# A change to a kernel

A Trainium2 kernel in raw Bass. Each change is traced through the code before it is run; then its result is given, and at the end why.

## The inputs

The reference program's inputs, by name, type and shape:

~~~text
L0_attn_x: float32 [4, 256, 256]
L0_attn_Wq: float32 [256, 256]
L0_attn_Wk: float32 [256, 128]
L0_attn_Wv: float32 [256, 128]
L0_attn_Wo: float32 [256, 256]
L0_attn_lam_q1: float32 [8]
L0_attn_lam_k1: float32 [8]
L0_attn_lam_q2: float32 [8]
L0_attn_lam_k2: float32 [8]
L0_attn_g: float32 [16]
L0_ffn_router_w: float32 [8, 256]
L0_ffn_gate_up_proj: float32 [8, 256, 1024]
L0_ffn_down_proj: float32 [8, 512, 256]
L0_ffn_shared_gate_w: float32 [256, 512]
L0_ffn_shared_up_w: float32 [256, 512]
L0_ffn_shared_down_w: float32 [512, 256]
~~~

## The kernel

This version passes the check below. Parts that the changes do not touch are left out, as marked.

~~~python
from contextlib import ExitStack
import math
import concourse.bass as bass
from concourse import mybir
ALU = mybir.AluOpType
ACT = mybir.ActivationFunctionType
AX_X = mybir.AxisListType.X
F32 = mybir.dt.float32
F32R = mybir.dt.float32r
BF16 = mybir.dt.bfloat16
I32 = mybir.dt.int32
U32 = mybir.dt.uint32
P = 128
BATCH, SEQ, DIM = 4, 256, 256
TILES = BATCH * SEQ // P
HALVES = SEQ // P
KC = DIM // P
EXPERTS, INNER = 8, 512
SHARED = EXPERTS
FC = INNER // P
ROUTED_MAX = TILES + EXPERTS - 1
ROUTED_SLOTS = ROUTED_MAX + 1
HEADS, KV_HEADS = 16, 8
QSUB, KSUB = 2 * HEADS, 2 * KV_HEADS
HD = DIM // HEADS // 2
VD = 2 * HD
SLOT = 32
GROUPS = QSUB // 4
SPAN = 3 * P
LN_EPS, RMS_EPS = 1e-5, 1e-6
LAMBDA_INIT = 0.8 - 0.6 * math.exp(-0.3 * 12)
ALL_GROUPS = BATCH * GROUPS
LAG_B, LAG_PV, LAG_DIF, LAG_SUM, AHEAD = 2, 3, 4, 5, 3
FIRST = 5
RING, RING_T = 8, 4
SET_OF = {("A", 0): 0, ("A", 1): 1, ("B", 0): 0, ("B", 1): 2}
ROWS_A, ROWS_B = 3 * HD, 3 * HD + 2
TURNS = TILES // 2
LESS = (0, 1, TILES, TILES + 1)
N_CONST = 16
N_SMALL, N_LATE = 3, 5 + P // VD
WARM_UP = 4
QK_LIMIT = 2.0 ** 60
N_QKV = DIM + 2 * KV_HEADS * VD
def bass_macaron(nc, x_in, wq, wk, wv, wo, lam_q1, lam_k1, lam_q2, lam_k2, g, router_t, gate_up,
                 down, sh_gate, sh_up, sh_down, ident_in, tables_in, rope_in, out):
    x_rows = x_in.rearrange("b (i p) d -> (b i p) d", p=P)
    out_rows = out.rearrange("b (i p) d -> (b i p) d", p=P)
    with ExitStack() as ctx:
        def sb(name, shape, dt=F32):
            return ctx.enter_context(nc.sbuf_tensor(name, shape, dt))
        def sem(name):
            return ctx.enter_context(nc.semaphore(name))
        w_gu = sb("w_gu", [P, EXPERTS + 1, KC, 2 * INNER])
# ... lines 55 to 57 left out
        w_rt = sb("w_rt", [P, KC, EXPERTS])
        ident = sb("ident", [P, P])
        tables = sb("tables", [P, 4, P], BF16)
        ident_b, mask_ts, mask_st, before = (tables[:, n, :] for n in range(4))
        ones_b = sb("ones_b", [P, P], BF16)
        rope = sb("rope", [P, HALVES, 2, HD])
        iota8 = sb("iota8", [P, EXPERTS])
        steps = sb("steps", [P, ROUTED_MAX + 1])
        steps_128 = sb("steps_128", [P, TILES])
        ones8 = sb("ones8", [P, EXPERTS])
        minus_half = sb("minus_half", [P, 1])
# ... lines 69 to 76 left out
        moved = sb("moved", [P, TILES, DIM])
        stats = sb("stats", [P, TILES, 6])
        mean_var = sb("mean_var", [P, TILES, 2])
        var_eps = sb("var_eps", [P, TILES])
        rstd = sb("rstd", [P, TILES])
# ... lines 82 to 95 left out
        pos_u = sb("pos_u", [P, TILES], U32)
# ... lines 97 to 112 left out
        v_all = sb("v_all", [P, TILES, KV_HEADS * VD])
        v_pad = sb("v_pad", [P, RING, HALVES, SLOT])
        probs = sb("probs", [P, 4, 2, SPAN])
        qk_in = work[:, 0:2, 0:SPAN].rearrange("p a (n d) -> p a n d", d=HD)
        rot_cos = probs[:, 0:2, 0, :].rearrange("p a (n d) -> p a n d", d=HD)
        rot_sin = probs[:, 0:2, 1, :].rearrange("p a (n d) -> p a n d", d=HD)
        q_pad = sb("q_pad", [P, RING, HALVES, 4, SLOT], F32R)
        k_pad = sb("k_pad", [P, RING_T, HALVES, 4, SLOT], F32R)
        ident_r = sb("ident_r", [P, P], F32R)
        qk_t = sb("qk_t", [P, RING_T, 2, SEQ], F32R)
        qm_t = sb("qm_t", [P, 2, SEQ], F32R)
        blk_max = sb("blk_max", [P, 4 * RING_T, 4])
        neg_max = sb("neg_max", [P, HALVES, 4 * RING_T])
        o_t = x_t[:].rearrange("p c t -> p (c t)")
        o_inv = sb("o_inv", [P, HALVES, 4])
        o_sc = sb("o_sc", [P, 2, HALVES, 4, VD])
        o_sq = sb("o_sq", [P, 2, HALVES, 2, VD])
        o_ms = sb("o_ms", [P, TILES * HEADS])
        o_me = sb("o_me", [P, TILES * HEADS])
        o_rs = sb("o_rs", [P, TILES * HEADS])
        attn = moved
        ps = ctx.enter_context(nc.psum_tensor("ps", [P, 8, 512], F32))
        B_GATE, B_UP, B_HT, B_XT, B_Y, B_LOGIT, B_RANK, B_COUNT = range(8)
        B_TURN = (B_HT, B_XT)
        B_MISC, B_O = 6, 7
        slots = nc.dram_tensor("slots", (ROUTED_SLOTS * P, DIM), F32).ap()
        s_x = [sem(f"x_loaded_{f}") for f in range(TURNS)]
        s_gathered = [sem(f"gathered_{j}") for j in range(TILES)]
        s_small = sem("small_loaded")
        s_late = sem("attention_vectors_loaded")
        s_wsh = sem("shared_weights_loaded")
        s_wex = sem("expert_weights_loaded")
        s_watt = sem("attention_weights_loaded")
        s_tables = sem("tables_ready")
        s_const = sem("pool_constants")
        s_zero = sem("slots_zeroed")
        s_lam = sem("lambda_steps")
        s_lame = sem("lambda_exps")
        s_dve = sem("dve_chain")
        s_pool = sem("pool_chain")
        s_stat = sem("ln_stats")
        s_mv = sem("ln_mean_var")
        s_rstd = sem("ln_rstd")
        s_xn = sem("xn_ready")
        s_turn = sem("tiles_turned")
# ... lines 158 to 160 left out
        s_qkv = sem("qkv_done")
        s_clamp = sem("qk_clamped")
        s_vall = sem("v_copied")
        s_cos = sem("cos_parts")
        s_sin = sem("sin_parts")
        s_rot = sem("qk_rotated")
        s_hi = sem("qk_high_parts")
# ... lines 168 to 178 left out
        s_exp = sem("exp_done")
# ... lines 180 to 199 left out
        class Chain:
            def __init__(self, eng, s, base=0, passed=None):
                self.eng, self.s, self.base, self.passed, self.n = eng, s, base, passed, 0
            def step(self, ins):
                self.n += 1
                ins.then_inc(self.s, 1)
                self.eng.wait_ge(self.s, self.base + self.n)
                if self.passed is not None:
                    self.eng.sem_inc(self.passed, 1)
        def one(t, j):
            return t[:, bass.ds(j, 1), :].rearrange("p a d -> p (a d)")
        def rows_of(t, b, g, cols):
            return t[:, bass.ds((b + g // GROUPS) * HALVES, HALVES), cols]
        def attention_steps(eng, step, before_loop=None, after_scores=None):
            for u in range(FIRST):
                step(0, u)
            if before_loop is not None:
                before_loop()
            with eng.Fori(0, BATCH - 1) as b:
                for u in range(FIRST, FIRST + GROUPS):
                    step(b, u)
            for u in range(FIRST + (BATCH - 1) * GROUPS, ALL_GROUPS + LAG_SUM):
                step(0, u)
                if u == ALL_GROUPS + LAG_B - 1 and after_scores is not None:
                    after_scores()
        def tile_count(eng, less=0):
            at = LESS.index(less)
            return eng.value_load(n_tiles[0:1, at:at + 1], min_val=2 * TILES - less,
                                  max_val=TILES + ROUTED_MAX - less)
        @block.sync
        def _(sp):
            sp.dma_start(ident[:], ident_in).then_inc(s_small, 16)
            for f in range(TURNS):
                sp.dma_start(x_res[:, 2 * f:2 * f + 2, :], x_rows[2 * f * P:2 * (f + 1) * P, :]
                             .rearrange("(j p) d -> p j d", p=P)).then_inc(s_x[f], 16)
            sp.dma_start(w_rt[:], router_t.rearrange("(c p) e -> p c e", p=P)).then_inc(s_small, 16)
            sp.dma_start(work[:, 0, :], tables_in.rearrange("p n m -> p (n m)")).then_inc(s_small, 16)
            sp.wait_ge(s_const, 1)
            sp.wait_ge(s_wsh, 16 * 3)
            sp.dma_start(slots.rearrange("(i p) d -> p i d", p=P),
                         zero_row[:].unsqueeze(1).to_broadcast([P, ROUTED_SLOTS, DIM]))\
                .then_inc(s_zero, 16)
            for e in range(EXPERTS):
                sp.dma_start(w_gu[:, e], gate_up[e].rearrange("(c p) f -> p c f", p=P))\
                    .then_inc(s_wex, 16)
                sp.dma_start(w_dn[:, e], down[e].rearrange("(c p) d -> p c d", p=P))\
                    .then_inc(s_wex, 16)
            for w, at in ((wq, 0), (wk, DIM), (wv, DIM + KV_HEADS * VD)):
                sp.dma_start(w_qkv[:, :, at:at + w.shape[1]], w.rearrange("(c p) n -> p c n", p=P))\
                    .then_inc(s_watt, 16)
            sp.dma_start(w_o[:], wo.rearrange("(c p) n -> p c n", p=P)).then_inc(s_watt, 16)
            sp.dma_start(rope[:], rope_in.rearrange("(i p) a d -> p i a d", p=P)).then_inc(s_late, 16)
            for n, v in enumerate((lam_q1, lam_k1, lam_q2, lam_k2)):
                sp.dma_start(lam_in[:, n, :], v.rearrange("(a d) -> a d", a=1).to_broadcast([P, HD]))\
                    .then_inc(s_late, 16)
            for h in range(P // VD):
                sp.dma_start(g_col[h * VD:(h + 1) * VD, :], g.rearrange("(d a) -> d a", a=1))\
                    .then_inc(s_late, 16)
            for k in range(2):
                s = ffn[k]
                sp.wait_ge(s["scattered"], 16 * TILES)
                sp.wait_ge(s["plan_ready"], 2)
                routed, last = tile_count(sp, TILES), tile_count(sp, TILES + 1)
                sp.dma_start(x_tile[:], slots[0:P, :]).then_inc(s["tile_loaded"], 16)
                sp.wait_ge(s["tile_turned"], 1)
                sp.dma_start(x_tile[:], slots[P:2 * P, :]).then_inc(s["tile_loaded"], 16)
                with sp.Fori(1, routed) as r:
                    sp.wait_ge(s["tile_turned"], r + 1)
                    sp.dma_start(x_tile[:], slots[bass.ds((r + 1) * P, P), :])\
                        .then_inc(s["tile_loaded"], 16)
                    sp.wait_ge(s["y_ready"], r + TILES)
                    sp.dma_start(slots[bass.ds((r - 1) * P, P), :], y_tile[:])\
                        .then_inc(s["y_stored"], 16)
                sp.wait_ge(s["y_ready"], routed + TILES)
                sp.dma_start(slots[bass.ds(last * P, P), :], y_tile[:])\
                    .then_inc(s["y_stored"], 16)
            with sp.Fori(0, TILES) as j:
                sp.wait_ge(s_res, 2 * TILES + j + 1)
                sp.dma_start(out_rows[bass.ds(j * P, P), :], one(x_res, j)).then_inc(s_out, 16)
            sp.wait_ge(s_out, 16 * TILES)
        @block.gpsimd
        def _(pool):
            chain = Chain(pool, s_pool)
            pool.memset(zero_row[:], 0.0).then_inc(s_const, 1)
            pool.memset(ones_b[:], 1.0).then_inc(s_const, 1)
            pool.memset(ones8[:], 1.0).then_inc(s_const, 1)
            pool.memset(minus_half[:], -0.5).then_inc(s_const, 1)
            pool.iota(iota8[:], [[1, EXPERTS]], base=-EXPERTS, channel_multiplier=0,
                      allow_small_or_imprecise_dtypes=True).then_inc(s_const, 1)
            pool.iota(steps[:], [[1, ROUTED_MAX + 1]], base=0, channel_multiplier=0,
                      allow_small_or_imprecise_dtypes=True).then_inc(s_const, 1)
            pool.iota(steps_128[:], [[P, TILES]], base=0, channel_multiplier=0,
                      allow_small_or_imprecise_dtypes=True).then_inc(s_const, 1)
            pool.memset(blk_max[:, :, 0:1], 3e38).then_inc(s_const, 1)
            for at, less in enumerate(LESS):
                pool.memset(n_base[:, at:at + 1], float(TILES - less)).then_inc(s_const, 1)
            pool.memset(k_pad[:].bitcast(F32), 1.0).then_inc(s_const, 1)
            pool.memset(q_pad[:].bitcast(F32), 0.0).then_inc(s_const, 1)
            pool.memset(v_pad[:], 0.0).then_inc(s_const, 1)
            pool.wait_ge(s_const, N_CONST - 1)
            pool.memset(v_pad[:, :, :, VD:VD + 1], 1.0).then_inc(s_const, 1)
            pool.wait_ge(s_const, N_CONST)
            def loop_wait(s, value):
                pool.wait_ge(s, value)
                pool.sem_inc(s_passed, 1)
            def rstds(n):
                for j in range(TILES):
                    pool.wait_ge(s_mv, n * TILES + j + 1)
                    chain.step(pool.tensor_scalar(var_eps[:, j:j + 1], mean_var[:, j, 1:2], LN_EPS, None,
                                                  ALU.add))
                    pool.tensor_tensor(rstd[:, j:j + 1], var_eps[:, j:j + 1], minus_half[:], ALU.pow)\
                        .then_inc(s_rstd, 1)
            def route(k):
                s = ffn[k]
                pool.wait_ge(s["score_ready"], 1)
                for j in range(TILES):
                    pool.tensor_tensor(moved[:, j, :], xn[:, j, :],
                                       score[:, j:j + 1].to_broadcast([P, DIM]), ALU.mult)\
                        .then_inc(s["scaled_ready"], 1)
                pool.wait_ge(s["pos_ready"], 1)
                pool.wait_ge(s["scaled_ready"], TILES)
                if k == 0:
                    pool.wait_ge(s_zero, 16)
                for j in range(TILES):
                    pool.indirect_dma_start(
                        out=slots, out_offset=bass.IndirectOffsetOnAxis(ap=pos_u[:, j:j + 1], axis=0),
                        in_=moved[:, j, :], in_offset=None).then_inc(s["scattered"], 16)
                pool.wait_ge(s["plan_ready"], 2)
                routed = tile_count(pool, TILES)
                pool.wait_ge(s["scattered"], 16 * TILES)
                loop_wait(s["y_stored"], routed * 16)
                for j in range(TILES):
                    pool.indirect_dma_start(
                        out=moved[:, j, :], out_offset=None, in_=slots,
                        in_offset=bass.IndirectOffsetOnAxis(ap=pos_u[:, j:j + 1], axis=0))\
                        .then_inc(s_gathered[j], 16)
            def rotary():
                pool.wait_ge(s_late, 16 * N_LATE)
                low, high = slice(0, HD // 2), slice(HD // 2, HD)
                for j in range(TILES):
                    sin = rope[:, j % HALVES, 1:2, :]
                    pool.wait_ge(s_clamp, j + 1)
                    if j >= 2:
                        pool.wait_ge(s_rot, 2 * (j - 1))
                    for to, frm in ((low, high), (high, low)):
                        pool.tensor_tensor(rot_sin[:, j % 2, :, to], qk_in[:, j % 2, :, frm],
                                           sin[:, :, to].to_broadcast([P, QSUB + KSUB, HD // 2]),
                                           ALU.mult).then_inc(s_sin, 1)
            def split(b, g):
                r = g % RING
                qd = slice(4 * (g % GROUPS) * HD, (4 * (g % GROUPS) + 4) * HD)
                q = rows_of(xn, b, g, qd).rearrange("p i (n d) -> p i n d", d=HD)
                k = rows_of(k_all, b, g, qd).rearrange("p i (n d) -> p i n d", d=HD)
                if g >= RING:
                    loop_wait(s_pv, b * GROUPS + g - RING + 1)
                vd = slice(g % GROUPS * VD, (g % GROUPS + 1) * VD)
                pool.tensor_copy(v_pad[:, r, :, 0:VD], rows_of(v_all, b, g, vd)).then_inc(s_hi, 1)
                for at in (0, 2):
                    pool.tensor_copy(q_pad[:, r, :, :, at * HD:(at + 1) * HD], q).then_inc(s_hi, 1)
                for at in (0, 1):
                    pool.tensor_copy(k_pad[:, g % RING_T, :, :, at * HD:(at + 1) * HD], k).then_inc(s_hi, 1)
                loop_wait(s_hi, (b * GROUPS + g + 1) * 5)
                pool.tensor_tensor(q_pad[:, r, :, :, HD:2 * HD], q,
                                   q_pad[:, r, :, :, 0:HD].bitcast(F32), ALU.subtract).then_inc(s_pad, 1)
                pool.tensor_tensor(k_pad[:, g % RING_T, :, :, 2 * HD:3 * HD], k,
                                   k_pad[:, g % RING_T, :, :, 0:HD].bitcast(F32), ALU.subtract).then_inc(s_pad, 1)
            def split_max(b, g):
                r, m = g % RING, slice(4 * (g % RING_T), 4 * (g % RING_T) + 4)
                loop_wait(s_row, b * GROUPS + g + 1)
                pool.tensor_copy(q_pad[:, r, :, :, ROWS_A], neg_max[:, :, m]).then_inc(s_neghi, 1)
                pool.wait_ge(s_neghi, b * GROUPS + g + 1)
                pool.tensor_tensor(q_pad[:, r, :, :, ROWS_A + 1], neg_max[:, :, m],
                                   q_pad[:, r, :, :, ROWS_A].bitcast(F32), ALU.subtract)\
                    .then_inc(s_neg, 1)
            def difference(b, g):
                hd = slice(2 * (g % GROUPS) * VD, (2 * (g % GROUPS) + 2) * VD)
                o = rows_of(attn, b, g, hd).rearrange("p i (n d) -> p i n d", d=VD)
                pair = o_sc[:, g % 2].rearrange("p i (n two) d -> p i n two d", two=2)
                loop_wait(s_scaled, b * GROUPS + g + 1)
                pool.tensor_tensor(o, pair[:, :, :, 0, :], pair[:, :, :, 1, :], ALU.add)\
                    .then_inc(s_dif, 1)
                loop_wait(s_dif, b * GROUPS + g + 1)
                pool.tensor_tensor(o_sq[:, g % 2], o, o, ALU.mult).then_inc(s_sq, 1)
            def attention(b, u):
                if 0 <= u - LAG_DIF < ALL_GROUPS:
                    difference(b, u - LAG_DIF)
                if u + AHEAD < ALL_GROUPS:
                    split(b, u + AHEAD)
                if u < ALL_GROUPS:
                    split_max(b, u)
            rstds(0)
            route(0)
            rstds(1)
            rotary()
            pool.wait_ge(s_rot, 2 * TILES)
            for g in range(AHEAD):
                split(0, g)
            attention_steps(pool, attention)
            rstds(2)
            route(1)
        @block.vector
        def _(dve):
            chain = Chain(dve, s_dve)
            def layernorm(n, arrive):
                for u in range(TILES + 4):
                    if u < TILES:
                        arrive(u)
                    j = u - 1
                    if 0 <= j < TILES:
                        if n > 0:
                            dve.wait_ge(s_res, n * TILES + j + 1 - TILES)
                        dve.bn_stats(stats[:, j, :], x_res[:, j, :]).then_inc(s_stat, 1)
                    j = u - 2
                    if 0 <= j < TILES:
                        dve.wait_ge(s_stat, n * TILES + j + 1)
                        dve.bn_aggr(mean_var[:, j, :], stats[:, j, :]).then_inc(s_mv, 1)
                    j = u - 4
                    if 0 <= j < TILES:
                        dve.wait_ge(s_rstd, n * TILES + j + 1)
                        dve.tensor_scalar(xn[:, j, :], x_res[:, j, :], mean_var[:, j, 0:1],
                                          rstd[:, j:j + 1], ALU.subtract, ALU.mult).then_inc(s_xn, 1)
            def loaded(j):
                if j % 2 == 0:
                    dve.wait_ge(s_x[j // 2], 16)
            def add_routed(k):
                def arrive(j):
                    dve.wait_ge(s_gathered[j], 16 * (k + 1))
                    dve.scalar_tensor_tensor(x_res[:, j, :], moved[:, j, :], 0.5, x_res[:, j, :],
                                             ALU.mult, ALU.add).then_inc(s_res, 1)
                return arrive
            def add_projected(j):
                dve.wait_ge(s_proj, j + 1)
                dve.tensor_tensor(x_res[:, j, :], x_res[:, j, :], ps[:, j % 2, 0:DIM], ALU.add)\
                    .then_inc(s_res, 1)
# ... lines 434 to 448 left out
            def plan(k):
# ... lines 450 to 463 left out
                chain.step(dve.tensor_reduce(pos[:], place2, AX_X, ALU.add))
                dve.tensor_copy(pos_u[:], pos[:]).then_inc(s["pos_ready"], 1)
                wide = [P, ROUTED_MAX + 1, EXPERTS]
                chain.step(dve.tensor_tensor(past, e_end[:].unsqueeze(1).to_broadcast(wide),
# ... lines 468 to 471 left out
                dve.tensor_scalar(n_tiles[:], n_base[:], e_end[:, EXPERTS - 1:EXPERTS], None,
                                  ALU.add).then_inc(s["plan_ready"], 1)
            def experts(k):
                s = ffn[k]
                def shared_x(i, x):
                    dve.wait_ge(s["gate_up_done"], i)
                    dve.tensor_copy(x_t[:].rearrange("p c t -> p (c t)"), x).then_inc(s["tile_t_ready"], 1)
                def turned(i):
                    dve.wait_ge(s["tile_turned"], i - (TILES - 1))
                    dve.wait_ge(s["gate_up_done"], i)
                    dve.tensor_copy(x_t[:], ps[:, B_XT, 0:DIM].rearrange("p (c t) -> p c t", t=P))\
                        .then_inc(s["tile_t_ready"], 1)
                def hidden(i):
                    dve.wait_ge(s["silu_done"], i + 1)
                    dve.wait_ge(s["hidden_turned"], i)
                    dve.tensor_tensor(hid, act_g, ps[:, B_UP, :], ALU.mult)\
                        .then_inc(s["hidden_ready"], 1)
                def add_shared(i, x):
                    dve.wait_ge(s["y_done"], i + 1)
                    dve.scalar_tensor_tensor(x, ps[:, B_Y, 0:DIM], 0.5, x, ALU.mult, ALU.add)\
                        .then_inc(s["y_ready"], 1)
                def copy_routed(i):
                    dve.wait_ge(s["y_done"], i + 1)
                    dve.tensor_copy(y_tile[:], ps[:, B_Y, 0:DIM]).then_inc(s["y_ready"], 1)
                dve.wait_ge(s_turned, (1, 4)[k] * TURNS)
                xs = xn_t[:].rearrange("p t c m -> p t (c m)")
                dve.tensor_copy(x_t[:].rearrange("p c t -> p (c t)"), xs[:, 0, :])\
                    .then_inc(s["tile_t_ready"], 1)
                shared_x(1, xs[:, 1, :])
                hidden(0)
                choose(k)
                shared_x(2, xs[:, 2, :])
                hidden(1)
                add_shared(0, x_res[:, 0, :])
                plan(k)
                with dve.Fori(2, TILES - 1) as i:
                    shared_x(i + 1, one(xs, i + 1))
                    hidden(i)
                    add_shared(i - 1, one(x_res, i - 1))
                turned(TILES)
                hidden(TILES - 1)
                add_shared(TILES - 2, x_res[:, TILES - 2, :])
                turned(TILES + 1)
                hidden(TILES)
                add_shared(TILES - 1, x_res[:, TILES - 1, :])
                n = tile_count(dve)
                turned(TILES + 2)
                hidden(TILES + 1)
                copy_routed(TILES)
                with dve.Fori(TILES + 2, n) as i:
                    turned(i + 1)
                    hidden(i)
                    dve.wait_ge(s["y_stored"], (i - (TILES + 1)) * 16)
                    copy_routed(i - 1)
                dve.wait_ge(s["y_stored"], tile_count(dve, TILES + 1) * 16)
                dve.wait_ge(s["y_done"], n)
                dve.tensor_copy(y_tile[:], ps[:, B_Y, 0:DIM]).then_inc(s["y_ready"], 1)
            def rotary():
                def add(j):
                    dve.wait_ge(s_cos, j + 1)
                    dve.wait_ge(s_sin, 2 * (j + 1))
                    dve.tensor_tensor(q_all[:, j], rot_cos[:, j % 2, 0:QSUB], rot_sin[:, j % 2, 0:QSUB],
                                      ALU.add).then_inc(s_rot, 1)
                    twice = [P, KSUB, 2, HD]
                    dve.tensor_tensor(k_all[:, j].rearrange("p (n u d) -> p n u d", u=2, d=HD),
                                      rot_cos[:, j % 2, QSUB:].unsqueeze(2).to_broadcast(twice),
                                      rot_sin[:, j % 2, QSUB:].unsqueeze(2).to_broadcast(twice),
                                      ALU.add).then_inc(s_rot, 1)
                for j in range(TILES):
                    dve.wait_ge(s_qkv, j + 1)
                    if j >= 2:
                        dve.wait_ge(s_sin, 2 * (j - 1))
                    dve.tensor_scalar(qk_in[:, j % 2].rearrange("p n d -> p (n d)"), ps[:, j % 2, 0:SPAN],
                                      QK_LIMIT, -QK_LIMIT, ALU.min, ALU.max).then_inc(s_clamp, 1)
                    if j >= 1:
                        add(j - 1)
                    dve.wait_ge(s_clamp, j + 1)
                    dve.tensor_tensor(rot_cos[:, j % 2], qk_in[:, j % 2],
                                      rope[:, j % HALVES, 0:1, :].to_broadcast([P, QSUB + KSUB, HD]),
                                      ALU.mult).then_inc(s_cos, 1)
                add(TILES - 1)
            def row_max(b, g):
# ... lines 554 to 564 left out
            def scale(b, g):
                o = ps[:, B_O, SEQ:2 * SEQ].rearrange("p (i r d) -> p i r d", i=HALVES, d=SLOT)
                dve.wait_ge(s_ot, b * GROUPS + g + 1)
                dve.reciprocal(o_inv[:], o[:, :, :, VD]).then_inc(s_inv, 1)
                dve.wait_ge(s_inv, (b * GROUPS + g) * 2 + 1)
                odd = o_inv[:].rearrange("p i (n two) -> p i n two", two=2)[:, :, :, 1]
                dve.tensor_scalar(odd, odd, neg_lam[:], None, ALU.mult).then_inc(s_inv, 1)
                if g >= 2:
                    dve.wait_ge(s_dif, b * GROUPS + g - 1)
# ... lines 574 to 577 left out
            def sum_squares(b, g):
                dve.wait_ge(s_sq, b * GROUPS + g + 1)
                o = o_ms[:].rearrange("p (t n) -> p t n", n=HEADS)
                dve.tensor_reduce(rows_of(o, b, g, slice(2 * (g % GROUPS), 2 * (g % GROUPS) + 2)),
                                  o_sq[:, g % 2], AX_X, ALU.add).then_inc(s_ms, 1)
            def attention(b, u):
                if u < ALL_GROUPS:
                    row_max(b, u)
                if 0 <= u - LAG_SUM < ALL_GROUPS:
                    sum_squares(b, u - LAG_SUM)
                if 0 <= u - LAG_PV < ALL_GROUPS:
                    scale(b, u - LAG_PV)
            def normalise(part):
                tiles = (range(0, TILES - HALVES), range(TILES - HALVES, TILES))[part]
                n = slice(tiles[0] * HEADS, (tiles[-1] + 1) * HEADS)
                dve.wait_ge(s_ms, (tiles[-1] + 1) * GROUPS // HALVES)
                dve.tensor_scalar(o_me[:, n], o_ms[:, n], 1.0 / VD, RMS_EPS, ALU.mult, ALU.add)\
                    .then_inc(s_mean, 1)
                dve.wait_ge(s_root, part + 1)
                chain.step(dve.reciprocal(o_rs[:, n], o_me[:, n]))
                for j in tiles:
                    o = attn[:, j, :].rearrange("p (n d) -> p n d", d=VD)
                    dve.tensor_tensor(o, o, o_rs[:, j * HEADS:(j + 1) * HEADS].unsqueeze(2)
                                      .to_broadcast([P, HEADS, VD]), ALU.mult).then_inc(s_attn, 1)
            dve.memset(tile_expert[:, 0:TILES], SHARED).then_inc(s_dve, 1)
            chain.n += 1
            dve.wait_ge(s_const, N_CONST)
            dve.wait_ge(s_small, 16 * N_SMALL)
            dve.tensor_copy(tables[:].rearrange("p n m -> p (n m)"), work[:, 0, :]).then_inc(s_tables, 1)
            dve.tensor_copy(ident_r[:], ident[:]).then_inc(s_tables, 1)
            layernorm(0, loaded)
            experts(0)
            dve.wait_ge(s_late, 16 * N_LATE)
            pairs = lam_in[:].rearrange("p (n two) d -> p n two d", two=2)
            chain.step(dve.tensor_tensor(lam_pr[:], pairs[:, :, 0, :], pairs[:, :, 1, :], ALU.mult))
            dve.tensor_reduce(lam_s[:], lam_pr[:], AX_X, ALU.add).then_inc(s_lam, 1)
            dve.wait_ge(s_watt, 16 * 4)
            dve.tensor_scalar(w_o[:], w_o[:], g_col[:], 1.0 - LAMBDA_INIT, ALU.mult, ALU.mult)\
                .then_inc(s_wo, 1)
            dve.wait_ge(s_lame, 1)
            chain.step(dve.scalar_tensor_tensor(neg_lam[:], lam_e[:, 1:2], -LAMBDA_INIT, lam_e[:, 0:1],
                                                ALU.add, ALU.subtract))
            layernorm(1, add_routed(0))
            rotary()
            attention_steps(dve, attention, after_scores=lambda: normalise(0))
            normalise(1)
            layernorm(2, add_projected)
            experts(1)
            for j in range(TILES):
                add_routed(1)(j)
        @block.scalar
        def _(act):
# ... lines 630 to 635 left out
            def turned(n, fills=range(TURNS)):
                for f in fills:
                    act.wait_ge(s_turn, n * TURNS + f + 1)
                    act.activation(xn_t[:, 2 * f:2 * f + 2].rearrange("p a c t -> p (a c t)"),
                                   ps[:, B_TURN[f % 2], :], ACT.Copy).then_inc(s_turned, 1)
            def experts(k):
                s = ffn[k]
                def tile(i):
                    act.wait_ge(s["gate_up_done"], i + 1)
                    act.wait_ge(s["hidden_ready"], i)
                    act.activation(act_g, ps[:, B_GATE, :], ACT.Silu).then_inc(s["silu_done"], 1)
                    act.wait_ge(s["hidden_turned"], i + 1)
                    act.wait_ge(s["y_done"], i)
                    act.activation(hid_t.rearrange("p c t -> p (c t)"), ps[:, B_HT, :], ACT.Copy)\
                        .then_inc(s["hidden_t_ready"], 1)
                tile(0)
                act.wait_ge(s["top_ready"], 1)
                act.activation(score[:], top[:], ACT.Sigmoid).then_inc(s["score_ready"], 1)
                tile(1)
                with act.Fori(2, TILES) as i:
                    tile(i)
                act.wait_ge(s["plan_ready"], 2)
                n = tile_count(act)
                with act.Fori(TILES, n) as i:
                    tile(i)
            def copy_v():
                for j in range(TILES):
                    act.wait_ge(s_clamp, j + 1)
                    act.activation(v_all[:, j, :],
                                   ps[:, j % 2, SPAN:N_QKV],
                                   ACT.Copy).then_inc(s_vall, 1)
            def roots(part):
                n = (slice(0, (TILES - HALVES) * HEADS), slice((TILES - HALVES) * HEADS, None))[part]
                act.wait_ge(s_mean, part + 1)
                act.activation(o_me[:, n], o_me[:, n], ACT.Sqrt).then_inc(s_root, 1)
            def copy_qk(b, g):
                act.wait_ge(s_fill, b * GROUPS + g + 1)
                act.activation(qk_t[:, g % RING_T].rearrange("p a t -> p (a t)"), ps[:, B_MISC, :], ACT.Copy)\
                    .then_inc(s_filc, 1)
            def copy_qm(b, g):
                act.wait_ge(s_qm, b * GROUPS + g + 1)
                act.activation(qm_t[:, g % 2, :], ps[:, B_MISC, 0:SEQ], ACT.Copy).then_inc(s_qmc, 1)
            def copy_o(b, g):
                act.wait_ge(s_pv, b * GROUPS + g + 1)
                act.activation(o_t, ps[:, B_O, 0:SEQ], ACT.Copy).then_inc(s_oc, 1)
            def exponentials(b, g):
                for h in range(2):
                    st = SET_OF["B", h]
                    act.wait_ge(s_bscore, (b * GROUPS + g) * 2 + h + 1)
                    act.activation(probs[:, (2 * g + h) % 4], ps[:, 2 * st:2 * st + 2, 0:SPAN],
                                   ACT.Exp, scale=HD ** -0.5).then_inc(s_exp, 1)
            def attention(b, u):
                if 0 <= u - LAG_B < ALL_GROUPS:
                    copy_qm(b, u - LAG_B)
# ... lines 690 to 702 left out
            copy_qk(0, 1)
            attention_steps(act, attention, after_scores=lambda: roots(0))
            turned(2, range(TURNS - 1))
            roots(1)
# ... lines 707 to 710 left out
        def _(pe):
            def turn(n, src, ready, fills=range(TURNS)):
                for f in fills:
                    ready(f)
                    if n * TURNS + f >= 2:
                        pe.wait_ge(s_turned, n * TURNS + f - 1)
                    for m in range(2 * KC):
                        j, c = 2 * f + m // KC, m % KC
                        ins = pe.transpose(ps[:, B_TURN[f % 2], m * P:(m + 1) * P],
                                           src[:, j, c * P:(c + 1) * P], ident[:])
                    ins.then_inc(s_turn, 1)
            def ln_ready(n):
                return lambda f: pe.wait_ge(s_xn, n * TILES + 2 * f + 2)
            def logits(k):
                s = ffn[k]
                for j in range(TILES):
                    for c in range(KC):
                        ins = pe.matmul(ps[:, B_LOGIT, j * EXPERTS:(j + 1) * EXPERTS], xn_t[:, j, c, :],
                                        w_rt[:, c, :], start=(c == 0), stop=(c == KC - 1))
                ins.then_inc(s["logits_done"], 1)
            def ranks(k):
                s = ffn[k]
                pe.wait_ge(s["onehot_ready"], 1)
                for d in range(TILES):
                    pe.matmul(ps[:, B_RANK, d * EXPERTS:TILES * EXPERTS], before if d == 0 else ones_b[:],
                              onehot_b[:, 0:TILES - d].rearrange("p t e -> p (t e)"),
                              start=(d == 0), stop=(d == TILES - 1), skip_group_check=True)
                for j in range(TILES):
                    ins = pe.matmul(ps[:, B_COUNT, 0:EXPERTS], ones_b[:], onehot_b[:, j, :],
                                    start=(j == 0), stop=(j == TILES - 1))
                ins.then_inc(s["ranks_done"], 1)
            def experts(k):
                s = ffn[k]
                def turn_x(i):
                    pe.wait_ge(s["tile_loaded"], (i - (TILES - 1)) * 16)
                    pe.wait_ge(s["tile_t_ready"], i)
                    for c in range(KC):
                        ins = pe.transpose(ps[:, B_XT, c * P:(c + 1) * P], x_tile[:, c * P:(c + 1) * P],
                                           ident[:])
                    ins.then_inc(s["tile_turned"], 1)
                def gate_up_of(i, w):
# ... lines 752 to 758 left out
                def turn_hidden(i):
                    pe.wait_ge(s["hidden_ready"], i + 1)
                    pe.wait_ge(s["hidden_t_ready"], i)
                    for c in range(FC):
                        ins = pe.transpose(ps[:, B_HT, c * P:(c + 1) * P], hid[:, c * P:(c + 1) * P],
                                           ident[:])
                    ins.then_inc(s["hidden_turned"], 1)
                def down_of(i, w):
                    pe.wait_ge(s["hidden_t_ready"], i + 1)
                    pe.wait_ge(s["y_ready"], i)
                    for c in range(FC):
                        ins = pe.matmul(ps[:, B_Y, 0:DIM], hid_t[:, c, :], w(c),
                                        start=(c == 0), stop=(c == FC - 1))
                    ins.then_inc(s["y_done"], 1)
                def shared_gu(c, h):
                    return w_gu[:, SHARED, c, h * INNER:(h + 1) * INNER]
                def shared_dn(c):
                    return w_dn[:, SHARED, c, :]
                def gu(e):
                    return lambda c, h: w_gu[:, bass.ds(e, 1), c, h * INNER:(h + 1) * INNER]\
                        .rearrange("p a n -> p (a n)")
                def dn(e):
                    return lambda c: w_dn[:, bass.ds(e, 1), c, :].rearrange("p a n -> p (a n)")
# ... lines 782 to 816 left out
            def qkv():
                pe.wait_ge(s_watt, 16 * 4)
                for j in range(TILES):
                    pe.wait_ge(s_turned, TURNS + j // 2 + 1)
                    if j >= 2:
                        pe.wait_ge(s_vall, j - 1)
                    for c in range(KC):
                        ins = pe.matmul(ps[:, j % 2, :], xn_t[:, j, c, :], w_qkv[:, c, :],
                                        start=(c == 0), stop=(c == KC - 1))
                    ins.then_inc(s_qkv, 1)
            def scores(b, kind, g, h):
                st = SET_OF[kind, h]
                mask = mask_ts if kind == "A" else mask_st
                for m in range(2):
                    bank = ps[:, 2 * st + m, :]
                    pe.matmul(bank.rearrange("p (a c) -> p a c", a=2)[:, :, 0:P], ident_b,
                              mask.unsqueeze(1).to_broadcast([P, 2, P]), start=True, stop=False,
                              skip_group_check=True)
                for part in range(2):
                    for m in range(2):
                        r = SLOT * (2 * h + m)
                        bank = ps[:, 2 * st + m, :]
                        if kind == "A":
                            rows = slice(r, r + ROWS_A)
                            w = qk_t[rows, g % RING_T, 0, part * P:(part + 1) * P]
                            x = qk_t[rows, g % RING_T, 1, 0:(part + 1) * P]
                            o = bank[:, 0:P] if part == 0 else bank[:, P:SPAN]
                        else:
                            rows = slice(r, r + ROWS_B)
                            w = qk_t[rows, g % RING_T, 1, part * P:(part + 1) * P]
                            x = qm_t[rows, g % 2, part * P:SEQ]
                            o = bank[:, 0:SEQ] if part == 0 else bank[:, SEQ:SPAN]
                        ins = pe.matmul(o, w, x, start=False, stop=True, skip_group_check=True)
                ins.then_inc(s_ascore if kind == "A" else s_bscore, 1)
            def turn_pads(g, keys):
                for i in range(HALVES):
                    pad = k_pad[:, g % RING_T, i] if keys else q_pad[:, g % RING, i]
                    w = pad.rearrange("p n s -> p (n s)")
                    at = (HALVES * keys + i) * P
                    ins = pe.matmul(ps[:, B_MISC, at:at + P], w, ident_r[:], start=True, stop=True,
                                    skip_group_check=True)
                return ins
            def turn_qk(b, g):
                pe.wait_ge(s_pad, (b * GROUPS + g + 1) * 2)
                if g >= 1:
                    pe.wait_ge(s_filc, b * GROUPS + g)
                turn_pads(g, 0)
                turn_pads(g, 1).then_inc(s_fill, 1)
            def p_v(b, g):
                pe.wait_ge(s_exp, (b * GROUPS + g) * 2 + 2)
                if g >= 1:
                    pe.wait_ge(s_scaled, b * GROUPS + g)
                for i in range(HALVES):
                    for r in range(4):
                        pr = probs[:, (2 * g + r // 2) % 4, r % 2, :]
# ... lines 872 to 875 left out
            def turn_o(b, g):
                pe.wait_ge(s_oc, b * GROUPS + g + 1)
                for i in range(HALVES):
                    ins = pe.transpose(ps[:, B_O, SEQ + i * P:SEQ + (i + 1) * P], o_t[:, i * P:(i + 1) * P],
                                       ident[:])
                ins.then_inc(s_ot, 1)
            def attention(b, u):
                g_b, g_pv = u - LAG_B, u - LAG_PV
                with_b, with_pv = 0 <= g_b < ALL_GROUPS, 0 <= g_pv < ALL_GROUPS
                if u < ALL_GROUPS:
                    pe.wait_ge(s_filc, b * GROUPS + u + 1)
                    if g_b >= 1:
                        pe.wait_ge(s_exp, (b * GROUPS + g_b) * 2 - 1)
                    elif u >= 1:
                        pe.wait_ge(s_max, 2 * u - 1)
                    scores(b, "A", u, 0)
                    if u >= 1:
                        pe.wait_ge(s_max, (b * GROUPS + u) * 2)
                    scores(b, "A", u, 1)
                if with_b:
                    pe.wait_ge(s_neg, b * GROUPS + g_b + 1)
                    if u + 1 < ALL_GROUPS:
                        pe.wait_ge(s_filc, b * GROUPS + u + 2)
                    turn_pads(g_b, 0).then_inc(s_qm, 1)
                if with_pv:
                    p_v(b, g_pv)
                if with_b:
                    pe.wait_ge(s_qmc, b * GROUPS + g_b + 1)
                    if u < ALL_GROUPS:
                        pe.wait_ge(s_max, (b * GROUPS + u) * 2 + 1)
                    else:
                        pe.wait_ge(s_exp, (b * GROUPS + g_b) * 2 - 1)
                    scores(b, "B", g_b, 0)
                if with_pv:
                    turn_o(b, g_pv)
                if with_b:
                    if g_b >= 1:
                        pe.wait_ge(s_exp, (b * GROUPS + g_b) * 2)
                    scores(b, "B", g_b, 1)
                if u + 2 < ALL_GROUPS:
                    turn_qk(b, u + 2)
            def full_clock():
                pe.wait_ge(s_exp, (FIRST - LAG_B) * 2 - 1)
                for _ in range(WARM_UP):
                    pe.matmul(ps[:, 2 * SET_OF["A", 0], :], ident[:], w_gu[:, SHARED, 0, 0:INNER],
                              start=True, stop=True)
            def turn_attn(fills):
                turn(2, attn, lambda f: pe.wait_ge(s_attn, 2 * f + 2), fills)
            def project(tiles):
                pe.wait_ge(s_wo, 1)
                for j in tiles:
                    pe.wait_ge(s_turned, 2 * TURNS + j // 2 + 1)
                    if j >= 2:
                        pe.wait_ge(s_res, TILES + j - 1)
                    for c in range(KC):
                        ins = pe.matmul(ps[:, j % 2, 0:DIM], xn_t[:, j, c, :], w_o[:, c, :],
                                        start=(c == 0), stop=(c == KC - 1))
                    ins.then_inc(s_proj, 1)
            pe.wait_ge(s_small, 16 * N_SMALL)
            pe.wait_ge(s_const, N_CONST)
            pe.wait_ge(s_tables, 2)
            turn(0, xn, ln_ready(0))
            experts(0)
            turn(1, xn, ln_ready(1))
            qkv()
            turn_qk(0, 0)
            turn_qk(0, 1)
            attention_steps(pe, attention, full_clock)
            turn_attn(range(TURNS - 1))
            project(range(0, TILES - HALVES))
            turn_attn(range(TURNS - 1, TURNS))
            project(range(TILES - HALVES, TILES))
            turn(3, xn, ln_ready(2))
            experts(1)
_INS = ["L0_attn_x", "L0_attn_Wq", "L0_attn_Wk", "L0_attn_Wv", "L0_attn_Wo", "L0_attn_lam_q1",
        "L0_attn_lam_k1", "L0_attn_lam_q2", "L0_attn_lam_k2", "L0_attn_g", "L0_ffn_router_w",
        "L0_ffn_gate_up_proj", "L0_ffn_down_proj", "L0_ffn_shared_gate_w", "L0_ffn_shared_up_w",
        "L0_ffn_shared_down_w"]
def _constants():
    import numpy as np
    at = np.arange(P)
    hidden = np.float32(-3e38)
    tables = np.stack([np.eye(P), np.where(at[None, :] > at[:, None], hidden, 0.0),
                       np.where(at[:, None] > at[None, :], hidden, 0.0),
                       at[:, None] < at[None, :]], axis=1).astype(np.float32)
    freq = (1.0 / 10000.0 ** (np.arange(0, HD, 2, dtype=np.float32) / HD)).astype(np.float32)
    angle = np.arange(SEQ, dtype=np.float32)[:, None] * freq[None, :]
    cos, sin = np.cos(angle), np.sin(angle)
    rope = np.stack([np.concatenate([cos, cos], 1), np.concatenate([sin, -sin], 1)], axis=1)
    return {"ident": np.eye(P, dtype=np.float32), "tables": tables, "rope": rope.astype(np.float32)}
def kernel(**inputs):
    import numpy as _np
# ... lines 968 to 975 left out
    for name, a in given.items():
        a = _np.ascontiguousarray(a)
        arrays[f"in_{name}_dram"] = a
        args.append(nc.dram_tensor(f"in_{name}_dram", a.shape, _mybir.dt.from_np(a.dtype), kind="ExternalInput").ap())
    args.append(nc.dram_tensor("out_0_dram", (BATCH, SEQ, DIM), F32, kind="ExternalOutput").ap())
# ... lines 981 to 984 left out
~~~

## The check

Each version is built for the chip and then run in the instruction-level simulator with its race detector on. The run must end, and the outputs must be finite and agree with the reference within bounds. A version can fail by a data race, a semaphore race, a deadlock, NaN or inf, wrong values, a read of memory that it has not written, or a refusal by the build. The simulator fills memory that was never written with NaN and refuses most reads of bytes that still belong to an earlier tile.

## Change 1, to the kernel above

~~~diff
--- before.py
+++ after.py
@@ -38,8 +38,8 @@
 TURNS = TILES // 2
 LESS = (0, 1, TILES, TILES + 1)
 N_CONST = 16
-N_SMALL, N_LATE = 3, 5 + P // VD
-WARM_UP = 4
+N_SMALL, N_LATE = 2, 5 + P // VD
+WARM_UP = (3, 1, 1, 1, 1, 1, 0)
 QK_LIMIT = 2.0 ** 60
 N_QKV = DIM + 2 * KV_HEADS * VD
 def bass_macaron(nc, x_in, wq, wk, wv, wo, lam_q1, lam_k1, lam_q2, lam_k2, g, router_t, gate_up,
@@ -138,6 +138,7 @@
         slots = nc.dram_tensor("slots", (ROUTED_SLOTS * P, DIM), F32).ap()
         s_x = [sem(f"x_loaded_{f}") for f in range(TURNS)]
         s_gathered = [sem(f"gathered_{j}") for j in range(TILES)]
+        s_ident = sem("identity_loaded")
         s_small = sem("small_loaded")
         s_late = sem("attention_vectors_loaded")
         s_wsh = sem("shared_weights_loaded")
@@ -228,7 +229,7 @@
                                   max_val=TILES + ROUTED_MAX - less)
         @block.sync
         def _(sp):
-            sp.dma_start(ident[:], ident_in).then_inc(s_small, 16)
+            sp.dma_start(ident[:], ident_in).then_inc(s_ident, 16)
             for f in range(TURNS):
                 sp.dma_start(x_res[:, 2 * f:2 * f + 2, :], x_rows[2 * f * P:2 * (f + 1) * P, :]
                              .rearrange("(j p) d -> p j d", p=P)).then_inc(s_x[f], 16)
@@ -302,13 +303,12 @@
             def loop_wait(s, value):
                 pool.wait_ge(s, value)
                 pool.sem_inc(s_passed, 1)
-            def rstds(n):
-                for j in range(TILES):
-                    pool.wait_ge(s_mv, n * TILES + j + 1)
-                    chain.step(pool.tensor_scalar(var_eps[:, j:j + 1], mean_var[:, j, 1:2], LN_EPS, None,
-                                                  ALU.add))
-                    pool.tensor_tensor(rstd[:, j:j + 1], var_eps[:, j:j + 1], minus_half[:], ALU.pow)\
-                        .then_inc(s_rstd, 1)
+            def rstd_of(n, j):
+                pool.wait_ge(s_mv, n * TILES + j + 1)
+                chain.step(pool.tensor_scalar(var_eps[:, j:j + 1], mean_var[:, j, 1:2], LN_EPS, None,
+                                              ALU.add))
+                pool.tensor_tensor(rstd[:, j:j + 1], var_eps[:, j:j + 1], minus_half[:], ALU.pow)\
+                    .then_inc(s_rstd, 1)
             def route(k):
                 s = ffn[k]
                 pool.wait_ge(s["score_ready"], 1)
@@ -328,23 +328,15 @@
                 routed = tile_count(pool, TILES)
                 pool.wait_ge(s["scattered"], 16 * TILES)
                 loop_wait(s["y_stored"], routed * 16)
-                for j in range(TILES):
-                    pool.indirect_dma_start(
-                        out=moved[:, j, :], out_offset=None, in_=slots,
-                        in_offset=bass.IndirectOffsetOnAxis(ap=pos_u[:, j:j + 1], axis=0))\
-                        .then_inc(s_gathered[j], 16)
-            def rotary():
-                pool.wait_ge(s_late, 16 * N_LATE)
-                low, high = slice(0, HD // 2), slice(HD // 2, HD)
-                for j in range(TILES):
-                    sin = rope[:, j % HALVES, 1:2, :]
-                    pool.wait_ge(s_clamp, j + 1)
-                    if j >= 2:
-                        pool.wait_ge(s_rot, 2 * (j - 1))
-                    for to, frm in ((low, high), (high, low)):
-                        pool.tensor_tensor(rot_sin[:, j % 2, :, to], qk_in[:, j % 2, :, frm],
-                                           sin[:, :, to].to_broadcast([P, QSUB + KSUB, HD // 2]),
-                                           ALU.mult).then_inc(s_sin, 1)
+                behind = 4
+                for j in range(TILES + behind * (k == 0)):
+                    if j < TILES:
+                        pool.indirect_dma_start(
+                            out=moved[:, j, :], out_offset=None, in_=slots,
+                            in_offset=bass.IndirectOffsetOnAxis(ap=pos_u[:, j:j + 1], axis=0))\
+                            .then_inc(s_gathered[j], 16)
+                    if k == 0 and j >= behind:
+                        rstd_of(1, j - behind)
             def split(b, g):
                 r = g % RING
                 qd = slice(4 * (g % GROUPS) * HD, (4 * (g % GROUPS) + 4) * HD)
@@ -363,6 +355,22 @@
                                    q_pad[:, r, :, :, 0:HD].bitcast(F32), ALU.subtract).then_inc(s_pad, 1)
                 pool.tensor_tensor(k_pad[:, g % RING_T, :, :, 2 * HD:3 * HD], k,
                                    k_pad[:, g % RING_T, :, :, 0:HD].bitcast(F32), ALU.subtract).then_inc(s_pad, 1)
+            def rotary():
+                pool.wait_ge(s_late, 16 * N_LATE)
+                low, high = slice(0, HD // 2), slice(HD // 2, HD)
+                for j in range(TILES):
+                    if j in (3, 5, 7):
+                        pool.wait_ge(s_rot, 2 * HALVES)
+                        pool.wait_ge(s_vall, HALVES)
+                        split(0, (j - 3) // 2)
+                    sin = rope[:, j % HALVES, 1:2, :]
+                    pool.wait_ge(s_clamp, j + 1)
+                    if j >= 2:
+                        pool.wait_ge(s_rot, 2 * (j - 1))
+                    for to, frm in ((low, high), (high, low)):
+                        pool.tensor_tensor(rot_sin[:, j % 2, :, to], qk_in[:, j % 2, :, frm],
+                                           sin[:, :, to].to_broadcast([P, QSUB + KSUB, HD // 2]),
+                                           ALU.mult).then_inc(s_sin, 1)
             def split_max(b, g):
                 r, m = g % RING, slice(4 * (g % RING_T), 4 * (g % RING_T) + 4)
                 loop_wait(s_row, b * GROUPS + g + 1)
@@ -387,15 +395,15 @@
                     split(b, u + AHEAD)
                 if u < ALL_GROUPS:
                     split_max(b, u)
-            rstds(0)
+            for j in range(TILES):
+                rstd_of(0, j)
             route(0)
-            rstds(1)
             rotary()
             pool.wait_ge(s_rot, 2 * TILES)
-            for g in range(AHEAD):
-                split(0, g)
+            pool.wait_ge(s_vall, TILES)
             attention_steps(pool, attention)
-            rstds(2)
+            for j in range(TILES):
+                rstd_of(2, j)
             route(1)
         @block.vector
         def _(dve):
@@ -601,11 +609,11 @@
                                       .to_broadcast([P, HEADS, VD]), ALU.mult).then_inc(s_attn, 1)
             dve.memset(tile_expert[:, 0:TILES], SHARED).then_inc(s_dve, 1)
             chain.n += 1
+            layernorm(0, loaded)
             dve.wait_ge(s_const, N_CONST)
             dve.wait_ge(s_small, 16 * N_SMALL)
             dve.tensor_copy(tables[:].rearrange("p n m -> p (n m)"), work[:, 0, :]).then_inc(s_tables, 1)
             dve.tensor_copy(ident_r[:], ident[:]).then_inc(s_tables, 1)
-            layernorm(0, loaded)
             experts(0)
             dve.wait_ge(s_late, 16 * N_LATE)
             pairs = lam_in[:].rearrange("p (n two) d -> p n two d", two=2)
@@ -723,6 +731,8 @@
                 return lambda f: pe.wait_ge(s_xn, n * TILES + 2 * f + 2)
             def logits(k):
                 s = ffn[k]
+                if k == 0:
+                    pe.wait_ge(s_small, 16 * N_SMALL)
                 for j in range(TILES):
                     for c in range(KC):
                         ins = pe.matmul(ps[:, B_LOGIT, j * EXPERTS:(j + 1) * EXPERTS], xn_t[:, j, c, :],
@@ -730,6 +740,9 @@
                 ins.then_inc(s["logits_done"], 1)
             def ranks(k):
                 s = ffn[k]
+                if k == 0:
+                    pe.wait_ge(s_const, N_CONST)
+                    pe.wait_ge(s_tables, 2)
                 pe.wait_ge(s["onehot_ready"], 1)
                 for d in range(TILES):
                     pe.matmul(ps[:, B_RANK, d * EXPERTS:TILES * EXPERTS], before if d == 0 else ones_b[:],
@@ -888,6 +901,8 @@
                         pe.wait_ge(s_exp, (b * GROUPS + g_b) * 2 - 1)
                     elif u >= 1:
                         pe.wait_ge(s_max, 2 * u - 1)
+                    if u < FIRST:
+                        full_clock(WARM_UP[u + 1])
                     scores(b, "A", u, 0)
                     if u >= 1:
                         pe.wait_ge(s_max, (b * GROUPS + u) * 2)
@@ -914,9 +929,8 @@
                     scores(b, "B", g_b, 1)
                 if u + 2 < ALL_GROUPS:
                     turn_qk(b, u + 2)
-            def full_clock():
-                pe.wait_ge(s_exp, (FIRST - LAG_B) * 2 - 1)
-                for _ in range(WARM_UP):
+            def full_clock(n):
+                for _ in range(n):
                     pe.matmul(ps[:, 2 * SET_OF["A", 0], :], ident[:], w_gu[:, SHARED, 0, 0:INNER],
                               start=True, stop=True)
             def turn_attn(fills):
@@ -931,16 +945,16 @@
                         ins = pe.matmul(ps[:, j % 2, 0:DIM], xn_t[:, j, c, :], w_o[:, c, :],
                                         start=(c == 0), stop=(c == KC - 1))
                     ins.then_inc(s_proj, 1)
-            pe.wait_ge(s_small, 16 * N_SMALL)
-            pe.wait_ge(s_const, N_CONST)
-            pe.wait_ge(s_tables, 2)
+            pe.wait_ge(s_ident, 16)
             turn(0, xn, ln_ready(0))
             experts(0)
             turn(1, xn, ln_ready(1))
             qkv()
+            pe.wait_ge(s_vall, TILES)
+            full_clock(WARM_UP[0])
             turn_qk(0, 0)
             turn_qk(0, 1)
-            attention_steps(pe, attention, full_clock)
+            attention_steps(pe, attention)
             turn_attn(range(TURNS - 1))
             project(range(0, TILES - HALVES))
             turn_attn(range(TURNS - 1, TURNS))
~~~

### Trace

1. Diff, hunk by hunk.
 - `N_SMALL` goes 3 to 2; `WARM_UP` becomes a 7-tuple.
 - New semaphore `s_ident`; the `ident` DMA moves to it from `s_small`.
 - `rstds(n)` becomes `rstd_of(n, j)`.
 - `route` interleaves the gathers with `rstd_of(1, j - 4)` for k = 0.
 - `rotary` on Pool moves below `split` and calls `split(0, 0..2)` at j = 3, 5, 7.
 - Pool's main list drops `rstds` and the three splits, and adds a wait on `s_vall`.
 - On Vector, `layernorm(0, loaded)` moves ahead of the `s_const`/`s_small` waits and of the `tables` and `ident_r` copies.
 - `logits` and `ranks` take waits for k = 0.
 - `full_clock(n)` is called before A scores for u < 5 (bank 0), and once after `qkv`.
 - TensorE's opening waits become `s_ident` alone, and a wait on `s_vall` follows `qkv`.

2. `s_small` count. The remaining DMAs on it are `w_rt` and `work[:, 0, :]`, so the total is 32, and `16 * N_SMALL` is 32. The wait needs both DMAs in full, so no partial fill can meet it. The count agrees.

3. Readers of `ident`. TensorE's transposes follow `pe.wait_ge(s_ident, 16)`, which covers them. Vector also reads it: `dve.tensor_copy(ident_r[:], ident[:]).then_inc(s_tables, 1)`. Before the change, `s_small` at 48 included the `ident` DMA. Does anything order it now?
 - Vector's earlier waits are on `s_x[0..3]`, `s_stat`, `s_rstd`, `s_const`, `s_small` at 32.
 - `s_x[f]` is raised by the x DMAs, `s_small` by `w_rt` and the tables. None of these increments belongs to the `ident` DMA.
 - `s_rstd` comes from Pool. Pool up to `rstd_of(0, 7)` waits only on `s_const`, `s_mv` and its own chain, none of which comes from TensorE.
 - TensorE does wait on `s_ident`, but Vector's first wait on something downstream of TensorE lies in `experts(0)` (`s_turned`), after the copy.
 So no semaphore path runs from the `ident` DMA's completion to this read.

4. Does queue order supply it? The `ident` DMA is issued first on SP, ahead of the x tiles. The Trainium skill's page on DMA says completion is not FIFO per issuing engine, and that a dependent access should wait for the first DMA's completion semaphore. It also says a semaphore increment lands after every earlier write from the same SDMA engine. With 128 partitions on each of these DMAs (16 engines each), the bytes would very probably have landed by `s_small` = 32. That makes a wrong `ident_r` unlikely in value, but it rests on how the transfers are split, not on a wait for this DMA. A detector ordering accesses by each DMA's own semaphore sees the write of `ident` and Vector's read as unordered.

5. Moved layernorm. It reads `x_res` after `s_x` and writes `stats`, `mean_var`, `xn`. Pool's `minus_half` is written before Pool's own wait on `s_const` at `N_CONST`. `work[:, 0, :]` is not written by layernorm. No reader is left uncovered here.

6. TensorE's delayed waits. `w_rt` is read after the new `s_small` wait in `logits`; `ones_b` and `before` after `s_const` and `s_tables` in `ranks`. `ident_r` is first read in `turn_pads`, long after `s_tables` reached 2. The remaining body of `experts` on TensorE is partly left out.

7. `route` for k = 0: can it deadlock? The loop runs j = 0..11. At j = 4, gather 4 is issued, then `rstd_of(1, 0)` waits for `s_mv` = 9. Vector reaches aggregate 0 at u = 2, needing gathers 0..2, which are issued. At u = 4 Vector takes gather 4, then waits for `s_rstd` = 9, which Pool supplies. Middle, j = 7: `rstd_of(1, 3)` needs gather 5; gather 7 is out. Last, j = 11: `rstd_of(1, 7)` with every gather out. The waits progress, and the chain count stays 8 per norm.

8. Early splits. At j = 3 Pool waits `s_rot` = 4 and `s_vall` = 2. Vector's `add(1)` runs at its j = 2, needing `s_sin` = 4 from Pool's j = 0, 1: done. `split(0, 0)` reads tiles 0 and 1 only, which those counts cover. At j = 5 and 7 groups 1 and 2 use the same tiles. `s_hi` still rises 5 per group, so `(g + 1) * 5` holds. No cycle.

9. Could attention start while rotary still uses `probs`? `rot_cos` and `rot_sin` lie in `probs[:, 0:2]`. `exponentials` needs `s_bscore`, whose scores need `s_neg` from `split_max(0, 0)`, and Pool runs that after `pool.wait_ge(s_rot, 2 * TILES)`. This closes it.

10. Bank 0 under `full_clock`. After `qkv`, `s_vall` = 8 means ScalarE passed `s_clamp` = 8, so Vector's and ScalarE's reads of banks 0 and 1 are finished. In attention the calls stand behind the same `s_exp`/`s_max` waits as `scores(b, "A", u, 0)`, which restarts the bank with `start=True`. Indices `WARM_UP[1..5]` are in range, and u ≥ 5 in the loop skips the call. No collision follows.

11. Weighing. The moved waits, gathers, splits and warm-up matmuls are all closed. The one open access is Vector's copy of `ident` into `ident_r`, whose covering wait left with the move to `s_ident`. It exists on every schedule and comes early. The forecast is a data race on `ident` between its DMA and that copy; the remaining doubt is whether the detector credits the order among DMAs of one queue.

Verdict before the run: it fails with a data race (chance of passing: 24 in 100).

### Result

The version passed the check.

## Why change 1 passed

A near version failed with a data race:

~~~text
RaceCondition: Single-core race (core 0)
READ(v_all) without proper synchronization with prior op WRITE(v_all) which is Activation instruction #55, but this READ is only synchronized with Activation instructions through #54.
Prior Instruction I-2158 : ACT Activation wait:S[qk_clamped]>=2 out=[dt.float32@v_all_set+128:[[1024, 128], [1, 128]]] in=[dt.float32@ps_set+896:[[4096, 128], [1, 128]], 0, 1, 0] func=ActivationFunctionType.Copy  update:S[v_copied]++1
Current Instruction I-414 :  PL TensorCopy wait:S[qk_rotated]>=4 out=[dt.float32@v_pad_set:[[512, 128], [32, 2], [1, 16]]] in=[dt.float32@v_all_set:[[1024, 128], [128, 2], [1, 16]]]  update:S[qk_high_parts]++1
~~~

From that version to this one:

~~~diff
--- before.py
+++ after.py
@@ -362,4 +362,5 @@
                     if j in (3, 5, 7):
                         pool.wait_ge(s_rot, 2 * HALVES)
+                        pool.wait_ge(s_vall, HALVES)
                         split(0, (j - 3) // 2)
                     sin = rope[:, j % HALVES, 1:2, :]
@@ -400,4 +401,5 @@
             rotary()
             pool.wait_ge(s_rot, 2 * TILES)
+            pool.wait_ge(s_vall, TILES)
             attention_steps(pool, attention)
             for j in range(TILES):
~~~

The easiest place to break was `split(0, (j - 3) // 2)`, now inside `rotary`. It reads `v_all` tiles 0 and 1, written by ScalarE. `pool.wait_ge(s_rot, 2 * HALVES)` does not cover both: `s_rot` = 4 comes from `add(1)`, run at Vector's j = 2 after `s_qkv` = 3. The matmul for tile 2 had waited only on `pe.wait_ge(s_vall, j - 1)`, so `s_vall` = 1. The message states this: ordered through Activation #54, not #55, whose output `v_all_set+128` is tile 1. `pool.wait_ge(s_vall, HALVES)` adds it. Before the change, `s_rot` = 16 implied `s_vall` ≥ 6, enough for these splits.

The `ident` read by Vector also holds. The deciding rule is the Trainium skill's DMA page: each engine's increment lands only after that engine's earlier writes, and only the full count means completion. `ident`, the x tiles, `w_rt` and the tables each have 128 partitions outermost, hence 16 engines, with `ident` issued first on SP. Full `s_x[0]` or `s_small` = 32 therefore includes `ident`. Which ordering the simulator credits is not shown; by the page the order holds on trn2 (not run).

The trace in hindsight. Step 4 went wrong. It cited that an increment "lands after every earlier write from the same SDMA engine" and that there are "16 engines each", then still concluded that the order "rests on how the transfers are split, not on a wait for this DMA". It assumed, unchecked, that a detector credits only each DMA's own semaphore. The 128-partition shapes, the issue order on SP and the full-count wait `16 * N_SMALL` already close the access: the page's counterexample is a later DMA on fewer engines, and none is here.

Step 3's "no semaphore path" is therefore too narrow, since the later DMAs' increments carry the order, and step 11's race is not a fault. Step 8 reached the right verdict on the splits, but did not separate what `s_rot` = 4 covers of `v_all` (tile 0) from what `s_vall` = 2 adds (tile 1), the point on which the near version failed.

To carry over. When work moves earlier, recompute which producers the smaller wait count still implies, as with `s_rot` at 4 instead of 16. When a DMA loses its own wait, check whether later full-count DMAs on the same queue use the same engines before calling it a race.
